# A change to a kernel

A Trainium2 kernel in Tile. Each change is traced through the code before it is run; then its result is given, and at the end why.

## The inputs

From the reference program:

~~~python
kernel_name = 'mk_conv_attn_hybrid_d4_conv_nhwc96_4543e3'
~~~

The reference program's inputs, by name, type and shape:

~~~text
x: float32 [4, 64, 64, 96]
L0_conv_in_proj_w: float32 [384, 96]
L0_conv_conv_w: float32 [192, 1, 3, 3]
L0_conv_conv_b: float32 [192]
L0_conv_x_proj_w: float32 [4, 38, 192]
L0_conv_dt_w: float32 [4, 192, 6]
L0_conv_dt_b: float32 [4, 192]
L0_conv_A_logs: float32 [768, 16]
L0_conv_Ds: float32 [768]
L0_conv_ln_w: float32 [192]
L0_conv_ln_b: float32 [192]
L0_conv_out_proj_w: float32 [96, 192]
L1_conv_in_proj_w: float32 [384, 96]
L1_conv_conv_w: float32 [192, 1, 3, 3]
L1_conv_conv_b: float32 [192]
L1_conv_x_proj_weight: float32 [4, 38, 192]
L1_conv_dt_projs_weight: float32 [4, 192, 6]
L1_conv_dt_projs_bias: float32 [4, 192]
L1_conv_A_logs: float32 [768, 16]
L1_conv_Ds: float32 [768]
L1_conv_ln_gamma: float32 [192]
L1_conv_ln_beta: float32 [192]
L1_conv_out_proj_w: float32 [96, 192]
L2_attn_Wqkv: float32 [96, 288]
L2_attn_bqkv: float32 [288]
L2_attn_Wff: float32 [96, 96]
L2_attn_bff: float32 [96]
L2_ffn_W1: float32 [384, 96]
L2_ffn_b1: float32 [384]
L2_ffn_W2: float32 [96, 384]
L2_ffn_b2: float32 [96]
L3_attn_Wqkv: float32 [96, 288]
L3_attn_bqkv: float32 [288]
L3_attn_Wff: float32 [96, 96]
L3_attn_bff: float32 [96]
L3_ffn_W1: float32 [384, 96]
L3_ffn_b1: float32 [384]
L3_ffn_W2: float32 [96, 384]
L3_ffn_b2: float32 [96]
~~~

## The kernel

This version passes the check below. Parts that the changes do not touch are left out, as marked.

~~~python
from contextlib import ExitStack
import concourse.bass as bass
import concourse.tile as tile
from concourse import mybir
from concourse.masks import make_identity
from concourse._compat import with_exitstack
F32 = mybir.dt.float32
F16 = mybir.dt.float16
BF16 = mybir.dt.bfloat16
F8 = mybir.dt.float8e5
AF = mybir.ActivationFunctionType
ALU = mybir.AluOpType
C = 96
D = 192
N = 16
R = 6
K = 4
HW = 64
L = HW * HW
T = 512
NT = L // T
TB = 1024
NTB = L // TB
J = 3
NG = 2
GN = N // NG
# ... lines 27 to 29 left out
def kernel_body(ctx: ExitStack, tc: tile.TileContext, ins, out, layers=(0, 1, 2, 3)):
    nc = tc.nc
    NB = out.shape[0]
    wp = ctx.enter_context(tc.tile_pool(name="wp", bufs=1))
    sp = ctx.enter_context(tc.tile_pool(name="sp", bufs=1))
    ps = ctx.enter_context(tc.tile_pool(name="ps", bufs=1, space=bass.MemoryType.PSUM))
    dr = ctx.enter_context(tc.tile_pool(name="dr", bufs=1, space=bass.MemoryType.DRAM))
    def st(shape, dtype, tag, bufs, name=None):
        return sp.tile(shape, dtype, tag=tag, name=name or tag, bufs=bufs)
    def psB():
        return ps.tile([128, TB], F32, tag="psB", name="psB", bufs=2)
    def psY():
        return ps.tile([128, TB], F32, tag="psY", name="psY", bufs=1)
    def psM(shape):
        return ps.tile(shape, F32, tag="psM", name="psM", bufs=2)
    def rep(shape, name):
        return st(shape, F32, "rep", 11, name)
    def flow(shape, name, dtype=F32):
        return st(shape, dtype, "flow", 6, name)
    def part(shape, name):
        return st(shape, F32, "part", 4, name)
    def wide(shape, name):
        return st(shape, F32, "wide", 4, name)
    def thin(shape, name):
        return st(shape, F32, "thin", 3, name)
    def small(shape, name, dtype=F32):
        return st(shape, dtype, name, 2, name)
    ident = wp.tile([128, 128], F32, tag="ident", name="ident")
# ... lines 58 to 63 stand in the diff
    nc.sync.dma_start(hmask, ins["c_hmask"])
    m32 = thin([128, 32], "m32")
    nc.vector.tensor_add(m32, ident[:, 0:32], ident[:, 32:64])
    nc.vector.tensor_add(m32, m32, ident[:, 64:96])
    nc.vector.tensor_add(m32, m32, ident[:, 96:128])
    sel = wp.tile([96, N, 128], BF16, tag="sel", name="sel")
    for i in range(2):
        for h in range(2):
            nc.vector.tensor_copy(
                sel[:, i::2, 64 * h : 64 * h + 64],
                m32[0:96, N * i + h : N * i + N : 2].unsqueeze(2).broadcast_to([96, N // 2, 64]),
            )
    ident8 = wp.tile([128, 128], F8, tag="ident8", name="ident8")
    nc.vector.tensor_copy(ident8, ident, saturate=False)
    fold = wp.tile([128, 64], F32, tag="fold", name="fold")
    nc.vector.tensor_add(fold, ident[:, 0:64], ident[:, 64:128])
    minus = wp.tile([96, 2 * N], BF16, tag="minus", name="minus")
    nc.vector.tensor_scalar_mul(minus, m32[0:96], -1.0)
    def per_channel(name, cols, src, tag):
        t = wp.tile([128, J, cols], F32, tag=tag, name=tag)
        for i in range(2):
            nc.sync.dma_start(t[64 * i : 64 * i + 64], src.rearrange("(j c) k -> c j k", c=64))
        return t
    def scan_weights(li):
        p = f"L{li}_"
        a = wp.tile([128, K, J, N // 2], F32, tag=p + "a", name=p + "a")
        for h in range(2):
            for k in range(K):
                for j in range(J):
                    nc.sync.dma_start(
                        a[64 * h : 64 * h + 64, k, j],
                        ins[p + "alog"][k].rearrange("(j c) (q h) -> h j c q", c=64, h=2)[h, j],
# ... lines 96 to 126 stand in the diff
        w1 = st([C, n, 4 * C], F8, "wz", 1, "w1q")
        b1f = st([128, n, 3], F32, "b1f", 1)
        held = st([128, n * (6 * C + 1) + n * 3 * C // 4], F32, "wf", 1, "pj")
        pj = held[:, 0 : n * (6 * C + 1)].rearrange("p (n c) -> p n c", n=n)
        w2 = held[:, n * (6 * C + 1) :].bitcast(F8).rearrange("p (n m c) -> p n m c", n=n, m=3)
        def quantized(q, src, shape):
            t = wide(shape, "wq")
            nc.sync.dma_start(t, src)
# ... lines 135 to 137 left out
        for a, li in enumerate(at):
            p = f"L{li}_"
            nc.sync.dma_start(pj[0:C, a, 0 : 2 * C], ins[p + "wqkv"][:, C:])
            nc.sync.dma_start(pj[C : C + 1, a, 0 : 2 * C], ins[p + "bqkv"][:, C:])
            nc.sync.dma_start(pj[0 : C + 1, a, 2 * C : 3 * C + 1], ins[p + "wqt"])
            nc.sync.dma_start(pj[0:C, a, 3 * C + 1 : 4 * C + 1], ins[p + "wff"])
            nc.sync.dma_start(pj[C : C + 1, a, 4 * C + 1 : 5 * C + 1], ins[p + "bff"])
            yield from quantized(w1[:, a], ins[p + "w1"], [C, 4 * C])
            yield from quantized(w2[:, a], ins[p + "w2"].rearrange("(m p) c -> p m c", p=128), [128, 3, C])
            b1 = small([128, 3], "b1q", F8)
            yield from quantized(b1, ins[p + "b1"], [128, 3])
            nc.vector.tensor_copy(b1f[:, a], b1)
            b2 = small([128, C], "b2q", F8)
            yield from quantized(b2, ins[p + "b2"].partition_broadcast(128), [128, C])
            nc.vector.tensor_copy(pj[:, a, 5 * C + 1 :], b2)
            W[li] = {"pj": pj[0 : C + 1, a], "w1": w1[:, a], "w2": w2[:, a], "b1f": b1f[:, a],
                     "b2f": pj[:, a, 5 * C + 1 :]}
    MORE = 2
    eps = wp.tile([128, 1], F32, tag="eps", name="eps")
# ... lines 157 to 170 stand in the diff
            pm = psM([C, 1])
            nc.tensor.matmul(pm, gmat, mv[:, 0:1], start=True, stop=True)
            yield True
            mean = small([C, 1], "gmean")
            nc.vector.tensor_copy(mean, pm)
            dev = small([C, 1], "gdev")
            nc.vector.tensor_sub(dev, mv[:, 0:1], mean)
            nc.vector.tensor_mul(dev, dev, dev)
            nc.vector.tensor_add(dev, dev, mv[:, 1:2])
            yield False
            pv = psM([C, 1])
            nc.tensor.matmul(pv, gmat, dev, start=True, stop=True)
            yield True
            t = small([C, 1], "grs")
            nc.vector.tensor_scalar_add(t, pv, 1e-5)
            scale = small([C, 1], f"gscale{i}")
            nc.gpsimd.tensor_tensor(scale, t, mhalf[0:C, 0:1], ALU.pow)
            yield False
# ... lines 189 to 194 stand in the diff
            for i in range(2):
                r0, r1 = t * rows - 1, (t + 1) * rows + 1
                lo, hi = max(r0, 0), min(r1, HW)
                pad = wide([C, rows + 2, HW + 2], "pad")
                nc.vector.memset(pad[:, :, 0:1], 0.0)
                nc.vector.memset(pad[:, :, HW + 1 : HW + 2], 0.0)
                if lo > r0:
                    nc.vector.memset(pad[:, 0, 1 : HW + 1], 0.0)
                if hi < r1:
                    nc.vector.memset(pad[:, rows + 1, 1 : HW + 1], 0.0)
                inner = pad[:, lo - r0 : hi - r0, 1 : HW + 1]
                nc.sync.dma_start(inner, xin[i][:, lo * HW : hi * HW].rearrange("p (r c) -> p r c", c=HW))
                pads.append((pad, inner))
            return pads
        coming = load(0)
        for t in range(NT):
            pads, coming = coming, None
# ... lines 212 to 215 left out
            for j in range(J):
                px = psM([128, T])
                for tap in range(9):
                    for i in range(2):
                        nc.tensor.matmul(
                            px[64 * i : 64 * i + 64], w["wf"][:, tap, 64 * j : 64 * j + 64],
# ... lines 222 to 225 left out
                xo = thin([128, T], "xo")
                nc.scalar.activation(xo, px, AF.Silu, bias=w["cb"][:, j, :])
                pz = psM([128, T])
                for i in range(2):
                    nc.tensor.matmul(
                        pz[64 * i : 64 * i + 64], w["wz"][:, 64 * j : 64 * j + 64],
                        pads[i][0][:, 1 : 1 + rows, 1 : 1 + HW], start=True, stop=True,
                    )
                zo = thin([128, T], "zo")
                nc.scalar.activation(zo, pz, AF.Silu)
                nc.sync.dma_start(xc[:, j, t * T : (t + 1) * T], xo)
                nc.sync.dma_start(zg[:, j, t * T : (t + 1) * T], zo)
                if j == J - 1 and t + 1 < NT:
                    coming = load(t + 1)
# ... lines 240 to 262 stand in the diff
                    c = slice(2 * q + i, 2 * q + i + 1)
                    nc.scalar.activation(
                        yt[:, q, i], pt[:, i].rearrange("p (j c) -> p j c", j=J), AF.Copy, accum_out=tot[:, c]
                    )
                c = slice(2 * q, 2 * q + 2)
                nc.scalar.activation(nmean[:, c], tot[:, c], AF.Copy, scale=-1.0 / D)
                for i in range(2):
                    c = slice(2 * q + i, 2 * q + i + 1)
                    nc.scalar.activation(
# ... lines 272 to 283 stand in the diff
                yield True
            statistics(1, pts)
            yield False
            var = small([128, 4], "yvar")
            nc.scalar.activation(var, dev, AF.Identity, bias=eps, scale=1.0 / D)
            nb, rstd = small([128, 4], "ynb"), small([128, 4], "yrstd")
            nc.gpsimd.tensor_tensor(rstd, var, mhalf[:, 0:4], ALU.pow)
            nc.gpsimd.tensor_mul(nb, nmean, rstd)
            yield False
            yield False
            def normalize(q):
                for i in range(2):
                    c = 2 * q + i
# ... lines 297 to 341 stand in the diff
                tt = t if k == 0 else NTB - 1 - t
                img = lambda v: v[:, tt * TB : (tt + 1) * TB]
                view = lambda v: v if k == 0 else v[:, ::-1]
                return img, [(view, lambda o: o)], lambda py, v: [
                    (py[:, s * T : (s + 1) * T], view(v)[:, s * T : (s + 1) * T]) for s in range(2)
                ]
            cols = TB // HW
            tt = t if k == 1 else NTB - 1 - t
            img = lambda v: v.rearrange("p (h w) -> p h w", w=HW)[:, :, tt * cols : (tt + 1) * cols]
# ... lines 351 to 353 left out
            return img, [(view, lambda o: o.rearrange("p (w h) -> p w h", h=HW))], lambda py, v: [
                (py[:, s * T : (s + 1) * T], view(v)[:, s * cols // 2 : (s + 1) * cols // 2]) for s in range(2)
            ]
        img = lambda v: v[:, t * TB : (t + 1) * TB]
        if k == 0:
            return img, [(lambda v: v, lambda o: o)], None
# ... lines 360 to 371 left out
        def resumed(py, v):
            v = v.rearrange("p (a i b j) -> p a b i j", i=s, j=s, b=HW // s)
            return [(py[:, a * TB // n : (a + 1) * TB // n], v[:, a]) for a in range(n)]
        return img, [by_row(r) for r in range(s)] if s < n else [by_band(a) for a in range(n)], resumed
    def imaged(li, k, v):
        return v.rearrange("p (h w) -> p h w", h=HW) if li == 0 and k in (1, 3) else v
    def prepare(ph, k, t):
        li = phases[ph][0]
        img, views, resumed = pieces(li, k, t)
        p = {"views": views, "img": img, "resumed": resumed, "dus": [None] * J, "deltas": [None] * J}
        xs, deltas = [], []
        halves = [slice(s * T, (s + 1) * T) for s in range(2)]
# ... lines 384 to 389 stand in the diff
                dtw = st([76, J, 128], F32, "dtw", 1)
                nc.sync.dma_start(dtw[64:76], ins[f"L{li}_dtw"][k])
                order[0] = (xp, dtw)
        def load(j):
            if k == 0:
                xs.append(st([128, TB], F32, "xs", 3))
                nc.sync.dma_start(xs[j], img(xcd[ph][:, j, :]))
                return
            r = imaged(li, k, st([128, TB], F32, "delta", 3, "xraw"))
            nc.sync.dma_start(r, img(xcd[ph][:, j, :]))
            raws.append(r)
        def permute(j):
            xs.append(st([128, TB], F32, "xs", 3))
            for src, dst in views:
                nc.scalar.copy(dst(xs[j]), src(raws[j]))
        def project(s, j):
            if j == 0:
                pps.append(psM([76, T]))
# ... lines 408 to 417 left out
        def cut(s, q):
            of = taken.pop(s) if q else pps[s][0 : 2 * N]
            nc.scalar.copy(p["parts"][32 * q : 32 * q + 32, halves[s]], of)
        def take(s, q):
            of = taken[s] = psM([2 * N, T])
            part = slice(0, 32 * q + 32)
# ... lines 424 to 441 left out
        def twice(key, j, i, h):
            if i == 0 and h == 0:
                p[key][j] = [st([128, TB], F32, "dup", 12, key[:-1]) for _ in range(2)]
            of = (deltas if key == "deltas" else xs)[j]
# ... lines 446 to 483 left out
    def spread(task):
        _, at, v, n = task
        r = reps[at, v, n] = rep([128, TB], "crep" if v else "brep")
        row = 2 * N * v + N * (n % 2) + n - n % 2
# ... lines 488 to 490 left out
        at, g, j, n = tiles[i]
# ... lines 492 to 499 left out
        at, g, j, n = tiles[i]
# ... lines 501 to 506 left out
    def decays(i, out):
        at, g, j, n = tiles[i]
        ph, k, t = blocks[at]
# ... lines 510 to 512 left out
    def product(i):
        at, g, j, n = tiles[i]
        if n not in POOL_N:
            nc.vector.tensor_mul(scanned[i][0], scanned[i][0], made[at]["dus"][j][n % 2])
    def scan(i):
        at, g, j, n = tiles[i]
        pb, f = scanned[i]
        c = j * N + n
        t = blocks[at][2]
        a, bu = (pb, f[:, 1:]) if n in POOL_N else (f[:, 1:], pb)
        nc.vector.tensor_tensor_scan(
            f[:, 1:], a, bu, 0.0 if t == 0 else states[at - 1][:, c : c + 1], ALU.mult, ALU.add
        )
        if t < NTB - 1:
            if at not in states:
                states[at] = st([128, J * N], F32, "state", 2)
            nc.scalar.copy(states[at][:, c : c + 1], f[:, TB : TB + 1])
    def weigh(i):
        at, g, j, n = tiles[i]
        f = scanned[i][1]
        nc.gpsimd.tensor_mul(f[:, 0:TB], f[:, 1:], reps[at, 1, n])
# ... lines 534 to 566 stand in the diff
        ph, k, t = blocks[at]
        py = sums.pop((at, g, j))
        if g < NG - 1:
            sums[at, j] = part([128, TB], "ysum")
            nc.scalar.copy(sums[at, j], py)
            return
        yb = imaged(phases[ph][0], k, part([128, TB], "ynew"))
        for src, dst in made[at]["views"]:
            nc.scalar.copy(src(yb), dst(py))
        nc.sync.dma_start(made[at]["img"](yd[ph][:, j, :]), yb)
    Q = TB // 128
    class Step:
        def __init__(self, engine, us, take=(), give=(), wait=(), mark=None, forks=()):
            self.engine, self.us, self.take, self.give = engine, us, take, give
            self.wait, self.mark, self.forks = wait, mark, forks
    def run(threads, pools):
        busy, marks = {}, {}
        pools = {tag: [[0.0, slot] for slot in slots] for tag, slots in pools.items()}
        state = [[0.0, order, thread, next(thread), {}] for order, thread in enumerate(threads)]
        def start(s):
            at, step = max(s[0], busy.get(s[3].engine, 0.0)), s[3]
            for m in step.wait:
                if m not in marks:
                    return None
                at = max(at, marks[m])
            for tag in step.take:
                if not pools[tag]:
                    return None
                at = max(at, min(free for free, _ in pools[tag]))
            return at
# ... lines 597 to 608 stand in the diff
                pools[tag].append([s[0], s[4].pop(tag)[1]])
            if step.mark:
                marks[step.mark] = s[0]
            state += [[s[0], s[1] + (m + 1) / 100, f, next(f), {}] for m, f in enumerate(step.forks)]
            try:
                s[3] = s[2].send(got[0] if len(got) == 1 else got)
# ... lines 615 to 632 stand in the diff
        tn = to if ones else to[:, 3, 0 : Q * C].rearrange("p (q c) -> p q c", c=C)
        if ones:
            nc.gpsimd.memset(tn[:, :, C : C + 1], 1.0)
        nc.scalar.activation(nb, tot, AF.Copy, scale=-0.5)
        for q in range(Q):
            nc.scalar.activation(
# ... lines 639 to 645 stand in the diff
                pn[:, q * 128 : (q + 1) * 128], tn[:, q, :], ident if ones else ident8, start=True, stop=True
            )
        return to, pn
    def gram(b, li, t, xt, pg):
# ... lines 650 to 656 stand in the diff
        if (b, li) not in begun:
            begun.add((b, li))
            nc.vector.tensor_copy(grams[b], pg)
        else:
            nc.vector.tensor_add(grams[b], pg, grams[b])
        return tT
    def attention(b, pg):
        for li in ends:
            pj, g = W[li]["pj"], None
# ... lines 666 to 670 left out
            yield Step("PE", 0.4, take=("G",), wait=[("gram", b, li, t) for t in range(NTB)])
            p = product(C + 1, grams[b], wk)
            yield Step("ACT", 0.3)
            gk = small([C + 1, C], "gm")
            nc.scalar.copy(gk, p)
            yield Step("PE", 0.4)
            p = product(C, wv, gk)
            yield Step("DVE", 0.3)
            vk = small([C + 1, C], "gm")[0:C]
            nc.vector.tensor_mul(vk, p, hmask)
            yield Step("PE", 0.4)
            p = product(C, vk, wo)
            yield Step("ACT", 0.3)
            nc.scalar.copy(out[0:C, 0:C], p)
            yield Step("PE", 0.4)
            p = product(C + 1, wq, out[:, 0:C])
            yield Step("ACT", 0.3, give=("G",), mark=("mm", b, li))
            nc.scalar.copy(mixed[b], p)
    def attended(b, li, xt, tT):
# ... lines 690 to 701 stand in the diff
        yield Step("DVE", 1.25, give=("psB",))
        tq, hq = quants[0:C, 0], quants[:, 1:]
        nc.vector.tensor_copy(tq, pn, saturate=False)
        def hidden(m):
            ph = yield Step("PE", 0.7, take=("psB",))
            for h in range(2):
                hh = slice(h * T, (h + 1) * T)
# ... lines 709 to 721 stand in the diff
                for m in range(3):
                    nc.tensor.matmul(
                        pz[:, q, 0:C], hq[:, m, a * 128 : (a + 1) * 128], w["w2"][:, m, :],
                        start=(m == 0), stop=(m == 2),
                    )
            o16 = yield Step("ACT", 0.5, take=("o16",), give=(tag,), mark=("o", *key, h))
# ... lines 728 to 736 stand in the diff
        yield Step(None, 0.0, wait=[("x", *key, h) for h in range(2)])
    def quarter(b, t, pg):
        fresh = [("tail", 4 * t + 3)] if b >= NB - 2 else []
        xt = yield Step(None, 4.0, take=("xt",), wait=fresh)
        nc.sync.dma_start(xt, xtd[b][t * TB : (t + 1) * TB].rearrange("(a p) c -> p a c", p=128))
        for m, li in enumerate(ends):
            if m == 0:
                tT = yield from gram(b, li, t, xt, pg)
            yield from attended(b, li, xt, tT)
            yield from feed_forward((b, li, t), W[li], xt)
            if m + 1 < len(ends):
                tT = yield from gram(b, ends[m + 1], t, xt, pg)
        yield Step(None, 3.0, give=("xt",))
        nc.sync.dma_start(out[b, t * TB : (t + 1) * TB].rearrange("(a p) c -> p a c", p=128), xt)
    def late(m, banks={}):
        if m not in banks:
            banks[m] = psM([128, T])
        return banks[m]
# ... lines 755 to 757 left out
    pairs = NB // 2
    last = max(li for li in layers if li < 2)
    phases = [(li, pair) for li in (0, 1) if li in layers for pair in range(pairs)]
    xcd, zgd, yd = (
        [dr.tile([128, J, L], F32, tag=f"{n}{ph}", name=f"{n}{ph}") for ph in range(len(phases))]
        for n in ("xcd", "zgd", "yd")
    )
    xd = {(li, b): dr.tile([C, L], F32, tag=f"xd{li}{b}", name=f"xd{li}{b}") for li in (0, 1) for b in range(NB)}
    xtd = [dr.tile([L, C], F32, tag=f"xtd{b}", name=f"xtd{b}") for b in range(NB)]
    xof = {b: ins["x"][b] for b in range(NB)}
    xins = []
    for li, pair in phases:
        two = (2 * pair, 2 * pair + 1)
        xins.append([xof[b] for b in two])
        xof.update({b: xd[li, b] for b in two})
    done, ready = [[0] for _ in phases], [0]
    cw, tw = {}, {}
    def conv(ph):
        li = phases[ph][0]
        if li not in cw:
            cw[li] = conv_weights(li)
# ... lines 779 to 791 stand in the diff
            yield from convs[0]
        if ph + 1 < len(phases) and ph == 0:
            yield from conv(1)
        if ph > 0:
            yield from tail(ph - 1)
            if ph + 1 < len(phases):
                yield from conv(ph + 1)
        if ph + 1 == len(phases):
            yield from mlp_weights()
            yield from tail(ph, range(rest))
    blocks = [(ph, k, t) for ph in range(len(phases)) for k in range(K) for t in range(NTB)]
    tiles = [(at, g, j, n) for at in range(len(blocks)) for g in range(NG) for j in range(J)
             for n in range(g * GN, (g + 1) * GN)]
    per = NG * J * GN
    made, reps, sums, states, scanned, order = {}, {}, {}, {}, {}, [None]
    end = len(tiles)
    now, rest = [0], (L - TB) // 256
    with tc.manual_schedule(engines=MANUAL):
        convs = [conv(0)]
# ... lines 811 to 816 stand in the diff
        aside, holds, todo = None, False, {}
        def advance():
            nonlocal aside, holds
            holds = next(aside, None) if aside is not None else None
            if holds is None:
                aside = None
        rows = [row for at in range(len(blocks)) for g in range(NG) for row in rows_of(at, g)]
        for i in range(-9, end + 4):
            while rows and rows[0][0] <= i:
                spread(rows.pop(0))
            if 0 <= i + 7 < end and tiles[i + 7][1] == 0 and tiles[i + 7][3] == 0:
                recall(i + 7)
            if 0 <= i + 2 < end:
                begin(i + 2)
            if 0 <= i - 3 < end and tiles[i - 3][3] % GN == GN - 1:
                flush(i - 3)
            if 0 <= i - 2 < end and tiles[i - 2][3] % 2:
# ... lines 834 to 874 left out
        def remaining():
            nonlocal aside
            t = 0
            while t < L // 256:
# ... lines 879 to 882 left out
                if aside is None:
                    aside = tail(len(phases) - 1, range(rest, L // 256))
                advance()
        bank = psY()
        pg = bank[0 : C + 1, 0 : C + 1]
        def several(n, shape, dtype, tag, bufs, name):
            return [st(shape, dtype, tag, bufs, name) for _ in range(n)]
        spare = flow([128, TB], "spare")
        pools = {
            "xt": several(12, [128, Q, C], F32, "dup", 12, "xt") + several(4, [128, Q, C], F32, "part", 4, "xt"),
            "tT": several(11, [C + 1, TB], F32, "rep", 11, "tT") + several(5, [C + 1, TB], F32, "flow", 6, "tT"),
            "tn": several(3, [128, Q, C + 1], F32, "delta", 3, "tn"),
            "quants": several(3, [128, 4, TB], F8, "xs", 3, "quants"),
            "h16": several(2, [128, TB], F16, "spB", 2, "h16"),
            "stats": [spare[:, 96 * m : 96 * m + 96] for m in range(6)],
            "o16": [spare[:, 576 + 192 * m : 768 + 192 * m].bitcast(F16).rearrange("p (q c) -> p q c", c=C) for m in range(2)],
            "psB": [psB(), psB()], "psM": [0, 1], "G": [None], "O": [bank[:, T:]],
        }
# ... lines 901 to 907 stand in the diff
    x = np.asarray(inputs["x"])
    a["x"] = x.transpose(0, 3, 1, 2).reshape(x.shape[0], C, L)
    names = {
        0: ("x_proj_w", "dt_w", "dt_b", "ln_w", "ln_b"),
        1: ("x_proj_weight", "dt_projs_weight", "dt_projs_bias", "ln_gamma", "ln_beta"),
    }
    for li, (xp, dtw, dtb, lnw, lnb) in names.items():
        g = {k: np.asarray(inputs[f"L{li}_conv_{k}"]) for k in
             ("in_proj_w", "conv_w", "conv_b", xp, dtw, dtb, "A_logs", "Ds", lnw, lnb, "out_proj_w")}
        p = f"L{li}_"
        a[p + "win"] = g["in_proj_w"].T
        a[p + "cw"] = g["conv_w"].reshape(D, 9).T
        a[p + "cb"] = g["conv_b"].reshape(D, 1)
        px, pd = g[xp].reshape(K, R + 2 * N, J, 64), g[dtw].reshape(K, J, 64, R)
        both = np.zeros((K, 128, J, 76), np.float32)
        back = np.zeros((K, 12, J, 128), np.float32)
        for i in range(2):
            half = slice(64 * i, 64 * i + 64)
# ... lines 926 to 936 left out
    for li in (2, 3):
# ... lines 938 to 954 left out
def build(a, layers=(0, 1, 2, 3)):
# ... lines 956 to 965 left out
        kernel_body(tc, aps, out, layers=layers)
# ... lines 967 to 973 left out
~~~

## The check

Each version is built for the chip and then run in the instruction-level simulator with its race detector on. The run must end, and the outputs must be finite and agree with the reference within bounds. A version can fail by a data race, a semaphore race, a deadlock, NaN or inf, wrong values, a read of memory that it has not written, or a refusal by the build. The simulator fills memory that was never written with NaN and refuses most reads of bytes that still belong to an earlier tile. Tile gives a tile its slot at its first write; tiles of one tag take their slots in the order in which the code first writes them, while other ready work may be reordered; a deadlock over slots is found when the kernel is built.

## Change 1, to the kernel above

~~~diff
--- before.py
+++ after.py
@@ -58,6 +58,8 @@
     make_identity(nc, ident)
     mhalf = wp.tile([128, 32], F32, tag="mhalf", name="mhalf")
     nc.vector.memset(mhalf, -0.5)
+    fourth = wp.tile([128, 8], F32, tag="fourth", name="fourth")
+    nc.vector.memset(fourth, 0.25)
     gmat = wp.tile([C, C], F32, tag="gmat", name="gmat")
     nc.sync.dma_start(gmat, ins["c_gmat"])
     hmask = wp.tile([C, C], F32, tag="hmask", name="hmask")
@@ -96,31 +98,33 @@
                     )
         nc.scalar.activation(a, a, AF.Exp)
         nc.vector.tensor_scalar_mul(a, a, -1.0)
-        return {"a": a, "dtb": per_channel("dtb", K, ins[p + "dtb"], p + "dtb")}
-    W = {li: scan_weights(li) for li in layers if li < 2}
+        return {"a": a, "dtb": per_channel("dtb", K, ins[p + "dtb"], p + "dtb"),
+                "ds": per_channel("ds", K, ins[p + "ds"], p + "ds")}
+    W = {}
     def conv_weights(li):
         p = f"L{li}_"
         w = {"cb": per_channel("cb", 1, ins[p + "cb"], p + "cb")}
         wf = w["wf"] = st([C, 9, D], F32, "wf", 1)
         nc.sync.dma_start(wf, ins[p + "cw"].partition_broadcast(C))
-        wx = thin([C, D], "wx")
+        wx = st([C, D], F32, "wx", 1)
         nc.sync.dma_start(wx, ins[p + "win"][:, 0:D])
-        nc.vector.tensor_mul(wf, wf, wx.unsqueeze(1).broadcast_to([C, 9, D]))
         wz = w["wz"] = st([C, D], F32, "wz", 1)
         nc.sync.dma_start(wz, ins[p + "win"][:, D:])
+        w["join"] = lambda: nc.vector.tensor_mul(wf, wf, wx.unsqueeze(1).broadcast_to([C, 9, D]))
         return w
+    def skips(li):
+        dsum = small([128, J, 1], "dsum")
+        nc.vector.reduce_sum(dsum, W[li]["ds"], axis=mybir.AxisListType.X)
+        dg = W[li]["dg"] = st([128, J, 128], F32, "dg", 1)
+        for j in range(J):
+            nc.scalar.activation(dg[:, j, :], ident, AF.Copy, scale=dsum[:, j, :])
     def tail_weights(li):
         p = f"L{li}_"
-        lnw, lnb, ds = (per_channel(n, m, ins[p + n], p + n) for n, m in (("lnw", 1), ("lnb", 1), ("ds", K)))
+        lnw, lnb = (per_channel(n, 1, ins[p + n], p + n) for n in ("lnw", "lnb"))
         ow = st([128, J, C], F32, "w1", 1, "ow")
-        dsum = small([128, J, 1], "dsum")
-        dg = st([128, J, 128], F32, "dg", 1)
         for i in range(2):
             nc.sync.dma_start(ow[64 * i : 64 * i + 64], ins[p + "ow"].rearrange("(j c) o -> c j o", c=64))
-        nc.vector.reduce_sum(dsum, ds, axis=mybir.AxisListType.X)
-        for j in range(J):
-            nc.vector.tensor_scalar_mul(dg[:, j, :], ident, dsum[:, j, :])
-        return {"ow": ow, "lnw": lnw, "lnb": lnb, "dg": dg}
+        return {"ow": ow, "lnw": lnw, "lnb": lnb}
     def mlp_weights():
         at = [li for li in layers if li >= 2]
         n = max(len(at), 1)
@@ -157,14 +161,21 @@
     nc.vector.memset(eps, 1e-5)
     def conv_pieces(w, xin, xc, zg, done):
         norms = []
+        def part_of(n):
+            xb = wide([C, T], "xb")
+            nc.sync.dma_start(xb, xin[n // NT][:, n % NT * T : (n % NT + 1) * T])
+            return xb
+        xbs = [part_of(n) for n in range(3)]
+        yield False
+        yield False
         for i in range(2):
             stats = small([C, NT, 6], "gst")
             for t in range(NT):
-                xb = thin([C, T], "xb")
-                nc.sync.dma_start(xb, xin[i][:, t * T : (t + 1) * T])
                 if t:
                     yield False
-                nc.vector.bn_stats(stats[:, t, :], xb)
+                nc.vector.bn_stats(stats[:, t, :], xbs.pop(0))
+                if i * NT + t + 3 < 2 * NT:
+                    xbs.append(part_of(i * NT + t + 3))
             mv = small([C, 2], "gmv")
             nc.vector.bn_aggr(mv, stats)
             yield False
@@ -189,6 +200,8 @@
             shift = small([C, 1], f"gshift{i}")
             nc.vector.scalar_tensor_tensor(shift, mean, -1.0, scale, ALU.mult, ALU.mult)
             norms.append((scale, shift))
+        if "join" in w:
+            w.pop("join")()
         rows = T // HW
         def load(t):
             pads = []
@@ -240,23 +253,30 @@
                 if j == J - 1:
                     done[0] += 1
                 yield False
-    def tail_pieces(w, units, y, xc, zg, xin, xout, tokens, wide=wide, thin=thin, psM=psM):
+    def tail_pieces(w, units, y, zg, xin, xout, tokens):
         U = 256
+        def load(t):
+            tt = slice(t * U, (t + 1) * U)
+            yu, zu = (wide([128, J, U], n) for n in ("yu", "zu"))
+            nc.sync.dma_start(yu, y[:, :, tt])
+            nc.sync.dma_start(zu, zg[:, :, tt])
+            return yu, zu
+        coming = None
         for t in units:
-            while t * U >= flushed(y):
+            tt = slice(t * U, (t + 1) * U)
+            if coming is None:
+                while t * U >= flushed(y):
+                    yield False
+                coming = load(t)
                 yield False
-            tt = slice(t * U, (t + 1) * U)
-            yu, xu, yt, zu = (wide([128, J, U], n) for n in ("yu", "xu", "yt", "zu"))
+                yield False
+            (yu, zu), coming = coming, None
+            yt = wide([128, J, U], "yt")
             yt = yt.rearrange("p j (q c) -> p (j q c)", q=2).rearrange("p (q i j c) -> p q i j c", q=2, i=2, j=J)
             yn = yu.rearrange("p j c -> p (j c)").rearrange("p (q j i c) -> p q j i c", q=2, j=J, i=2)
-            nc.sync.dma_start(yu, y[:, :, tt])
-            nc.sync.dma_start(xu, xc[:, :, tt])
-            nc.sync.dma_start(zu, zg[:, :, tt])
             xr = st([C, 2, U], F32, "xr", 1)
             for i in range(2):
                 nc.sync.dma_start(xr[:, i, :], xin[i][:, tt])
-            yield False
-            yield False
             tot, nmean, dev = (small([128, 4], n) for n in ("ytot", "ynm", "ydev"))
             def statistics(q, pt):
                 for i in range(2):
@@ -272,12 +292,11 @@
                         pt[:, i], pt[:, i], AF.Square, bias=nmean[:, c], accum_out=dev[:, c]
                     )
             for q in range(2):
-                tok = slice(q * 128, (q + 1) * 128)
                 pt = psM([128, 2, D])
                 for j in range(J):
-                    o = pt[:, :, 64 * j : 64 * j + 64]
-                    nc.tensor.matmul(o, yu[:, j, tok], ident, start=True, stop=False)
-                    nc.tensor.matmul(o, xu[:, j, tok], w["dg"][:, j, :], start=False, stop=True)
+                    nc.tensor.matmul(
+                        pt[:, :, 64 * j : 64 * j + 64], yu[:, j, q * 128 : (q + 1) * 128], ident, start=True, stop=True
+                    )
                 if q:
                     statistics(0, pts)
                 pts = pt
@@ -297,45 +316,66 @@
                     nc.scalar.activation(
                         yn[:, q, :, i, :], yt[:, q, i], AF.Identity, bias=nb[:, c : c + 1], scale=rstd[:, c : c + 1]
                     )
-            normalize(0)
-            yield False
-            for q in range(2):
-                tok = slice(q * 128, (q + 1) * 128)
-                at = slice(t * U + q * 128, t * U + (q + 1) * 128)
+            def back(q):
                 pn = psM([128, J, 128])
                 for j in range(J):
                     nc.tensor.transpose(pn[:, j, :], yn[:, q, j].rearrange("p i c -> p (i c)"), ident)
-                yield True
+                return pn
+            def scaled(pn):
                 for j in range(J):
                     nc.scalar.activation(
                         pn[:, j, :], pn[:, j, :], AF.Identity, bias=w["lnb"][:, j, :], scale=w["lnw"][:, j, :]
                     )
-                yield True
-                yield True
-                gt = thin([128, J, 128], "gt")
-                nc.vector.tensor_mul(gt, pn, zu[:, :, tok])
-                if q == 0:
-                    normalize(1)
-                yield True
-                xo = thin([128, 2, C] if tokens else [C, 2, 128], "xn")
-                pos = [None, None]
+            def gate(q, pn):
+                g = zu[:, :, q * 128 : (q + 1) * 128]
+                nc.vector.tensor_mul(g, pn, g)
+            normalize(0)
+            yield False
+            pn0 = back(0)
+            normalize(1)
+            yield True
+            scaled(pn0)
+            pn1 = back(1)
+            yield True
+            scaled(pn1)
+            yield True
+            gate(0, pn0)
+            n = units.index(t) + 1
+            if n < len(units) and units[n] * U < flushed(y):
+                coming = load(units[n])
+            yield True
+            gate(1, pn1)
+            yield True
+            if tokens:
+                po = psM([128, 2, 2, 128])
+                xo = thin([128, 2, 2, C], "xn")
                 for i in range(2):
                     half = slice(64 * i, 64 * i + 64)
-                    po = pos[i] = psM([128, C] if tokens else [C, 128])
-                    if tokens:
-                        nc.tensor.matmul(po, xr[:, i, tok], ident[0:C, 0:C], start=True, stop=False)
-                    else:
-                        nc.tensor.matmul(po, ident[0:C, 0:C], xr[:, i, tok], start=True, stop=False)
+                    for q in range(2):
+                        tok = slice(q * 128, (q + 1) * 128)
+                        o = po[:, i, q, 0:C]
+                        nc.tensor.matmul(o, xr[:, i, tok], ident[0:C, 0:C], start=True, stop=False)
+                        for j in range(J):
+                            nc.tensor.matmul(o, zu[half, j, tok], w["ow"][half, j, :], start=False, stop=(j == J - 1))
+                    yield True
+                nc.scalar.copy(xo, po[:, :, :, 0:C])
+                for i in range(2):
+                    nc.sync.dma_start(xout[i][tt].rearrange("(q p) c -> p q c", p=128), xo[:, i])
+                ready[0] = t + 1
+            else:
+                xo = thin([C, 2, U], "xn")
+                pos = []
+                for i in range(2):
+                    half = slice(64 * i, 64 * i + 64)
+                    pos.append(psM([C, U]))
+                    nc.tensor.matmul(pos[i], ident[0:C, 0:C], xr[:, i, :], start=True, stop=False)
                     for j in range(J):
-                        g, o = gt[half, j, :], w["ow"][half, j, :]
-                        g, o = (g, o) if tokens else (o, g)
-                        nc.tensor.matmul(po, g, o, start=False, stop=(j == J - 1))
-                yield True
+                        nc.tensor.matmul(pos[i], w["ow"][half, j, :], zu[half, j, :], start=False, stop=(j == J - 1))
+                    yield True
                 for i in range(2):
                     nc.scalar.copy(xo[:, i, :], pos[i])
-                    nc.sync.dma_start(xout[i][at] if tokens else xout[i][:, at], xo[:, i, :])
-            if tokens:
-                ready[0] = t + 1
+                    nc.sync.dma_start(xout[i][:, tt], xo[:, i, :])
+            yield False
     def pieces(li, k, t):
         if li == 0:
             if k in (0, 2):
@@ -384,6 +424,10 @@
         raws, pps, rests, pds = [], [], [], []
         taken = {}
         def weights():
+            if li not in W:
+                W[li] = scan_weights(li)
+            if t == 0 and k == 0 and "dg" not in W[li]:
+                skips(li)
             if t == 0:
                 xp = st([128, J, 76], F32, "xp", 1)
                 nc.sync.dma_start(xp, ins[f"L{li}_xp"][k])
@@ -534,33 +578,31 @@
     def recall(i):
         at, g, j, n = tiles[i]
         ph, k, t = blocks[at]
-        if k:
-            sums[at, j] = imaged(phases[ph][0], k, part([128, TB], "yold"))
-            nc.sync.dma_start(sums[at, j], made[at]["img"](yd[ph][:, j, :]))
+        sums[at, j] = imaged(phases[ph][0], k, part([128, TB], "yold"))
+        nc.sync.dma_start(sums[at, j], made[at]["img"]((yd if k else xcd)[ph][:, j, :]))
     def resume(i):
         at, g, j, n = tiles[i]
+        ph, k, t = blocks[at]
         py = sums[at, g, j] = psY()
-        if g == 0 and blocks[at][1] == 0:
-            return
         old = sums.pop((at, j))
-        if g == 0:
+        of = W[phases[ph][0]]["dg"][:, j, :] if g == 0 and k == 0 else ident
+        if g == 0 and k:
             parts = made[at]["resumed"](py, old)
         else:
             parts = [(py[:, s * T : (s + 1) * T], old[:, s * T : (s + 1) * T]) for s in range(2)]
         banks = len(parts) * T // TB
         for m, (o, v) in enumerate(parts):
-            nc.tensor.matmul(o, ident, v, start=(m % banks == 0), stop=False)
+            nc.tensor.matmul(o, of, v, start=(m % banks == 0), stop=False)
     def gather(i):
         at, g, j, n = tiles[i]
         py = sums[at, g, j]
         two = [scanned.pop(e)[1] for e in (i - 1, i)]
-        fresh = g == 0 and blocks[at][1] == 0 and n == 1
         for s in range(2):
             ss = slice(s * T, (s + 1) * T)
             for e in range(2):
                 nc.tensor.matmul(
                     py[64 * e : 64 * e + 64, ss], fold, two[e][:, ss],
-                    start=fresh, stop=(n == g * GN + GN - 1),
+                    start=False, stop=(n == g * GN + GN - 1),
                 )
     def flush(i):
         at, g, j, n = tiles[i]
@@ -597,12 +639,17 @@
         while state:
             at, _, s = min((a, s[1], s) for s in state if (a := start(s)) is not None)
             step, got = s[3], []
+            cand=[('engine:'+str(step.engine), busy.get(step.engine,0.0))]+[('tag:'+t, min(f for f,_ in pools[t])) for t in step.take]+[('mark:'+str(m[0]), marks[m]) for m in step.wait]
+            w=max(cand,key=lambda x:x[1])
+            R=run.__dict__.setdefault('R',{})
+            if w[1]>s[0]: R[w[0]]=R.get(w[0],0)+w[1]-s[0]
+            S=run.__dict__.setdefault('S',{}); S[step.engine]=S.get(step.engine,0)+step.us; run.end=at
             for tag in step.take:
                 got.append(min(pools[tag], key=lambda slot: slot[0]))
                 pools[tag].remove(got[-1])
                 s[4][tag] = got[-1]
             got = [slot[1] for slot in got]
-            s[0] = at + step.us + 0.15
+            s[0] = at + step.us + (0.4 if step.engine == "PE" else 0.15)
             if step.engine:
                 busy[step.engine] = at + step.us
             for tag in step.give:
@@ -615,18 +662,19 @@
             except StopIteration:
                 state.remove(s)
     def normed(xt, ones):
-        held = yield Step("DVE", 3.1, take=("stats",))
+        held = yield Step("DVE", 2.0, take=("stats",))
         ts = held[:, 0 : 6 * Q].rearrange("p (q h s) -> p q h s", h=2, s=3)
         for q in range(Q):
             nc.vector.bn_stats(ts[:, q].rearrange("p h s -> p (h s)"), xt[:, q, :])
+        yield Step("POOL", 3.4)
         dif, tot, dev, rs, rstd, nb = (held[:, m * Q : m * Q + Q] for m in range(6, 12))
-        nc.vector.tensor_sub(dif, ts[:, :, 0, 1], ts[:, :, 1, 1])
-        nc.vector.tensor_add(tot, ts[:, :, 0, 1], ts[:, :, 1, 1])
-        nc.vector.tensor_add(dev, ts[:, :, 0, 2], ts[:, :, 1, 2])
-        nc.vector.scalar_tensor_tensor(dif, dif, C / 4, dif, ALU.mult, ALU.mult)
-        nc.vector.tensor_add(dev, dev, dif)
-        nc.vector.tensor_scalar(rs, dev, 1.0 / C, 1e-5, ALU.mult, ALU.add)
-        yield Step("POOL", 1.9)
+        nc.gpsimd.tensor_sub(dif, ts[:, :, 0, 1], ts[:, :, 1, 1])
+        nc.gpsimd.tensor_add(tot, ts[:, :, 0, 1], ts[:, :, 1, 1])
+        nc.gpsimd.tensor_add(dev, ts[:, :, 0, 2], ts[:, :, 1, 2])
+        nc.gpsimd.tensor_mul(dif, dif, dif)
+        nc.gpsimd.tensor_scalar(dev, dev, 1.0 / C, 1e-5, ALU.mult, ALU.add)
+        nc.gpsimd.tensor_mul(dif, dif, fourth[:, 0:Q])
+        nc.gpsimd.tensor_add(rs, dev, dif)
         nc.gpsimd.tensor_tensor(rstd, rs, mhalf[:, 0:Q], ALU.pow)
         nc.gpsimd.tensor_mul(tot, tot, rstd)
         to = yield Step("ACT", 3.9, take=("tn",) if ones else ("quants",))
@@ -639,7 +687,7 @@
                 tn[:, q, 0:C], xt[:, q, :], AF.Identity, bias=nb[:, q : q + 1], scale=rstd[:, q : q + 1],
                 **({} if ones else {"saturate": False})
             )
-        pn = yield Step("PE", 2.9 if ones else 1.2, take=("psB",), give=("stats",))
+        pn = yield Step("PE", 1.5 if ones else 1.0, take=("psB",), give=("stats",))
         pn = pn[0 : C + ones]
         for q in range(Q):
             nc.tensor.matmul(
@@ -650,7 +698,7 @@
         tn, pn = yield from normed(xt, 1)
         tT = yield Step("ACT", 1.0, take=("tT",), give=("psB",))
         nc.scalar.copy(tT, pn)
-        yield Step("PE", 2.2, take=("G",), give=("tn",))
+        yield Step("PE", 1.1, take=("G",), give=("tn",))
         for q in range(Q):
             nc.tensor.matmul(pg, tn[:, q, :], tn[:, q, :], start=(q == 0), stop=(q == Q - 1))
         yield Step("DVE", 0.3, give=("G",), mark=("gram", b, li, t))
@@ -690,12 +738,12 @@
         tag, n = ("psB", Q) if b < NB - 2 else ("psM", Q // 2)
         yield Step(None, 0.0, wait=(("mm", b, li),))
         for a in range(0, Q, n):
-            po = yield Step("PE", 0.28 * n, take=(tag,), give=("tT",) if a + n == Q else ())
+            po = yield Step("PE", 0.18 * n, take=(tag,), give=("tT",) if a + n == Q else ())
             po = (po if n == Q else late(po)).rearrange("p (q c) -> p q c", c=128)
             for q in range(n):
                 o = (a + q) * 128
                 nc.tensor.matmul(po[:, q, 0:C], tT[:, o : o + 128], mixed[b], start=True, stop=True)
-            yield Step("DVE", 1.0 if n == Q else 0.6, give=(tag,))
+            yield Step("DVE", 1.0 if n == Q else 0.65, give=(tag,))
             nc.vector.tensor_add(xt[:, a : a + n, :], po[:, :, 0:C], xt[:, a : a + n, :])
     def feed_forward(key, w, xt):
         quants, pn = yield from normed(xt, 0)
@@ -709,13 +757,13 @@
                 nc.tensor.matmul(ph[:, hh], w["w1"][:, m * 128 : (m + 1) * 128], tq[:, hh], start=True, stop=True)
             h16 = yield Step("ACT", 1.0, take=("h16",), give=("psB",))
             nc.scalar.copy(h16, ph)
-            yield Step("POOL", 1.2)
-            nc.gpsimd.tensor_scalar(h16, h16, w["b1f"][:, m : m + 1], 0.0, ALU.add, ALU.max)
-            yield Step("DVE", 0.75, give=("h16",), mark=("hq", *key, m))
+            yield Step("DVE", 0.6)
+            nc.vector.tensor_scalar(h16, h16, w["b1f"][:, m : m + 1], 0.0, ALU.add, ALU.max)
+            yield Step("DVE", 0.9, give=("h16",), mark=("hq", *key, m))
             nc.vector.tensor_copy(hq[:, m, :], h16, saturate=False)
         def outer(h):
             tag = "O" if key[0] < NB - 2 else "psM"
-            pz = yield Step("PE", 1.3, take=(tag,))
+            pz = yield Step("PE", 1.0, take=(tag,))
             pz = (pz if tag == "O" else late(pz)).rearrange("p (q c) -> p q c", c=128)
             for q in range(4):
                 a = 4 * h + q
@@ -728,9 +776,9 @@
             nc.scalar.copy(o16, pz[:, :, 0:C])
             yield Step("POOL", 0.95)
             nc.gpsimd.tensor_add(o16, o16, w["b2f"].unsqueeze(1).broadcast_to([128, 4, C]))
-            yield Step("DVE", 0.6, give=("o16",), mark=("x", *key, h))
+            yield Step("POOL", 0.95, give=("o16",), mark=("x", *key, h))
             xb = xt[:, 4 * h : 4 * h + 4, :]
-            nc.vector.tensor_add(xb, o16, xb)
+            nc.gpsimd.tensor_add(xb, o16, xb)
         yield Step(None, 0.0, forks=[hidden(m) for m in range(3)])
         yield Step(None, 0.0, wait=[("hq", *key, m) for m in range(3)], forks=[outer(h) for h in range(2)])
         yield Step(None, 0.0, give=("quants",), wait=[("o", *key, h) for h in range(2)])
@@ -779,13 +827,13 @@
         yield from conv_pieces(cw[li], xins[ph], xcd[ph], zgd[ph], done[ph])
     def flushed(y):
         return L if y is not yd[-1] else max(0, (now[0] - 8) // per - (len(blocks) - NTB)) * TB
-    def tail(ph, units=range(L // 256), **slots):
+    def tail(ph, units=range(L // 256)):
         li, pair = phases[ph]
         if li not in tw:
             tw[li] = tail_weights(li)
         yield from tail_pieces(
-            tw[li], units, yd[ph], xcd[ph], zgd[ph], xins[ph],
-            [xtd[2 * pair + i] if li == last else xd[li, 2 * pair + i] for i in range(2)], li == last, **slots
+            tw[li], units, yd[ph], zgd[ph], xins[ph],
+            [xtd[2 * pair + i] if li == last else xd[li, 2 * pair + i] for i in range(2)], li == last
         )
     def behind(ph):
         if ph == 0:
@@ -811,6 +859,8 @@
         while done[0][0] < TB // T:
             next(convs[0])
         made[0], plan, kept = prepare(*blocks[0])
+        if len(phases) > pairs:
+            W[phases[-1][0]] = scan_weights(phases[-1][0])
         for place in sorted(plan):
             for what, *arg in plan[place]:
                 what(*arg)
@@ -901,7 +951,7 @@
         threads = [remaining()]
         for b in range(NB):
             threads += [quarter(b, t, pg) for t in range(NTB)] + [attention(b, pg)]
-        run(threads, pools)
+        run(threads, pools); print('END', round(run.end,1), {k:round(v) for k,v in run.S.items()}, {k:round(v) for k,v in run.R.items()})
 def lay_out(inputs):
     import numpy as np
     a = {}
~~~

### Trace

Step 1. Hunks in order.
- `fourth`: new wp tile [128, 8], memset to 0.25.
- `scan_weights` also loads `ds`, and `W` starts empty. `wx` gets its own tag (bufs 1), the `wf` product becomes `w["join"]`, and `skips` builds `dsum` and `dg`. `tail_weights` loses both.
- `conv_pieces`: three `xb` tiles ahead in tag wide, two more yields, join after norms.
- `tail_pieces`: no `xu`, prefetch of `yu`/`zu`, gating inside `zu`, one psM tile per token unit or two [C, 256] tiles otherwise.
- `weights()` fills W and calls `skips`. `recall`, `resume` and `gather` seed psY from `xcd` times `dg` at k = 0.
- `run`: timing statistics, and a PE latency of 0.4.
- `normed`, `gram`, `attended`, `hidden`, `outer`: costs change, and some operations change engine.
- `tail` drops `**slots`. `W[phases[-1][0]]` is filled before the first plan. A print is added.

Step 2. `fourth` is read as `fourth[:, 0:Q]` with Q = 1024/128 = 8, exactly its width. Its memset is emitted at the top, so the bytes are written before any read.

Step 3. Does every read of W find a key? `W[0]` is set by `weights()` and `W[1]` right after `prepare(*blocks[0])`. The printed part of `prepare` does not touch W before `weights()`. Its later helpers are left out, so an eager W lookup there cannot be excluded. `skips(li)` runs where t == 0 and k == 0, after `scan_weights`, so `ds` has its DMA first. For phase 1 of layer 0 the test `"dg" not in W[li]` keeps the old tile. At the first layer 1 block the new `dg` takes the single slot. The last readers of the old one are the k = 0 resumes of the preceding phase, three directions earlier. No cycle there.

Step 4. `skips` operands: `reduce_sum` over [128, 3, 4] into [128, 3, 1] along X is a legal free-axis reduction. The activation takes SBUF `ident` and `scale=dsum[:, j, :]`, a [128, 1] pointer. The Trainium skill's ScalarE page allows scale as an immediate or a per-partition pointer.

Step 5. conv weights. `wf` and `wx` are loaded, and the join is emitted after both norms and before `load(0)` and the convolution matmuls. The second conv of a layer uses the same dict, where `"join" in w` is false, so nothing is multiplied twice. `wx` has one slot. Layer 1's `wx` comes after layer 0's join, so it finds the slot releasable.

Step 6. xb tiles in wide (4 slots). n = 0, 1, 2 are loaded first. At each trip `xbs.pop(0)` is read by bn_stats, then tile n + 3 is loaded if below 16. First trip: 0 read, 3 loaded. Trip i = 0, t = 7: 7 read, 10 loaded. Trip i = 1, t = 4: 12 read, 15 loaded. Trips 13 to 15 load nothing. `part_of(8)` gives xin[1], column 0, as it should. At most three tiles are live, and pads come after all of them are read. `behind` runs tails and convs one after another, so no second user of wide overlaps.

Step 7. Tail in wide. Unit 0: yu0, zu0 and yt0 fill three slots. At the prefetch yu1 takes the fourth. Does zu1 have to wait for something emitted later? The last readers of yu0 are the transposes in `back(1)`, already emitted, and the last reader of yt0 is `normalize(1)`, also emitted. yt1 is written after unit 0's output matmuls, the last readers of zu0. The steady state fits in the four slots. In the final unit of a range `n < len(units)` is false and nothing is left loaded. If the next unit is not yet flushed, `coming` stays None and the ordinary loop loads it later. Thus no stale `yd` is read: the prefetch tests `units[n] * U < flushed(y)`, the negation of the wait loop.

Step 8. PSUM use in the tail. pt is [128, 2, 192] = 384 fp32. Each j now has one start=True, stop=True matmul. Clearing the bank's bits does not disturb finished columns, since only bits are cleared (the Trainium skill's PSUM page). pn0 and pn1 take the two psM slots. `scaled(pn0)` runs on ACT while PE fills pn1, in another bank. `po` is 2·2·128 = 512 fp32, exactly one 2 KiB bank. Each (i, q) group ends with stop before the next starts, so no open group is cleared. po's slot belonged to a pn whose gate is emitted already. In the other branch two [C, 256] tiles follow both gates. The holds stay True until the copies, and a False comes only after them. As before, the first allocation after a False is single, then a held second.

Step 9. Gate: `tensor_mul(g, pn, g)` has one PSUM input, one SBUF input, and output over its own input, the same pattern element for element. The matmuls read `zu[half, j, tok]` after both gates. Shapes: lhsT [64, 128] with ow [64, 96] gives [128, 96] = o. Otherwise ow [64, 96] with zu [64, 256] gives [96, 256]. xo [128, 2, 2, 96] is copied whole, and `xout[i][tt]` with (q p) c gives [128, 2, 96]. Token order agrees with q·128 + p.

Step 10. Skip term. Formerly xc·sum(ds) was added in the tail. Now the seed at g = 0, k = 0 is `dg` times xcd. For k = 0 both layers use an identity view, so image order is scan order and halves s map directly. The value is flushed into yd, and later directions add through ident. It is counted once: g = 1 and k > 0 use ident. parts = 2, so banks = 1 and both matmuls start their own bank over 128 partitions. All quadrant bits are therefore set and `start=False` in `gather` accumulates.

Step 11. Is xcd written before `recall`? It is issued at the earliest seven tiles before the block, when the block's own projection has needed the same xcd columns. `made[at]` is already read at that place for k > 0. Part slots now follow the k > 0 pattern of yold, ysum and ynew, four slots. psY is now first written in `resume`, after the earlier flush, so the single slot does not close a loop.

Step 12. `run`. `start(s)` was not None, so every `pools[t]` is non-empty and every mark exists. Engine None is found by `busy.get` with its default. `run.R`, `run.S` and `run.end` exist after one trip. The times alter emission order and which slot of a pool a step takes. Can `late` hold both psM banks while `remaining` still allocates some? `late` follows mark ("mm", b, li), which needs gram of t = 3, which waits for ("tail", 15). `ready[0] = 16` is set after the final unit's last psM use. The only thing left is `yield False`, so the new order cannot deadlock there.

Step 13. `normed`: the old value was (dev + dif²·C/4)/C + eps, the new one dev/C + eps + dif²·0.25. With C = 96 they are equal. All operands are SBUF, legal on GpSimd, and each core reads its own partitions. `hidden` moves add and max onto DVE with an fp32 pointer. `outer` adds SBUF fp16 to fp32 on GpSimd. The cross-engine order between them comes from tile tracking.

Step 14. `tail` without `**slots`: the two printed callers pass only units. Space: wx adds 768 bytes and fourth 32, and thin and wide keep their maxima (2048 and 3072 bytes). The total cannot be formed from the printed lines.

Step 15. No fault follows from the printed lines. The riskiest new access is the prefetched `zu1` in tag wide, closed by `pn1 = back(1)` standing before `coming = load(units[n])`. Remaining doubt lies in the space total and in the unseen plan helpers that read W. The forecast is a pass.

Verdict before the run: it passes the check (chance of passing: 83 in 100).

### Result

The version failed with a data race.

~~~text
PsumBankConflict: PSUM bank conflict (core 0): PE WRITE(psM_39955) and the earlier PE WRITE(psM_39955) both use PSUM bank 0, partitions 0-31, and nothing orders them: the earlier instruction is PE instruction #15476 and engine PE is only synchronized with PE instructions through #15452. PSUM collision: two Tensor Engine matmuls from different row tiles (stationary operands at SBUF partitions 0 and 64, tiling mode 64x128) write the same PSUM bank quadrant (partitions 0-127 and 0-127) without ordering. The PE array runs different row tiles of one tiling mode concurrently; on trn2 this is NRT error 1004 (PSUM_COLLISION) at 4 or more fp32 columns per matmul and silently wrong sums at 1-2 columns.
Prior Instruction I-39964 :  PE Matmult out=[dt.float32@psM_39955_set+128:[[512, 128], [1, 96]]] in=[dt.float32@ow_39736_set+192:[[288, 64], [1, 96]], dt.float32@zu_39740_set+640:[[768, 64], [1, 128]]] start_tensor_calc=False stop_tensor_calc=True tile_size=(64, 128) tile_position=(0, 0) 
Current Instruction I-39966 :  PE Matmult out=[dt.float32@psM_39955_set+256:[[512, 128], [1, 96]]] in=[dt.float32@ow_39736_set+18432:[[288, 64], [1, 96]], dt.float32@zu_39740_set+49152:[[768, 64], [1, 128]]] start_tensor_calc=False stop_tensor_calc=False tile_size=(64, 128) tile_position=(64, 0) 
~~~

## Trying a fix

Two TensorE writes to one bank, #15476 being the earlier, have no ordering: PE is synchronized only through #15452. The earlier I-39964 writes psM+128 from zu+640 = 2·256+128: i = 0, q = 1, j = 2, row tile 0. I-39966 writes psM+256 from zu+49152 = 64·768: i = 1, q = 0, j = 0, row tile 64. The change's `po = psM([128, 2, 2, 128])` puts both `half` values in one bank; before, each i had its own `pos[i]`. Disjoint columns and closed groups do not help, and neither does the hold between the two i. Its own bank for each of these two K = 64 row tiles, or a completion wait or an explicit drain between them, would cure it. One psM tile per i, holding both q, restores the former separation, as the other branch already does. The printed K = 96 and K = 128 products show no second such pair.

~~~diff
--- before.py
+++ after.py
@@ -348,17 +348,18 @@
             yield True
             if tokens:
-                po = psM([128, 2, 2, 128])
+                pos = []
                 xo = thin([128, 2, 2, C], "xn")
                 for i in range(2):
                     half = slice(64 * i, 64 * i + 64)
+                    pos.append(psM([128, 2, 128]))
                     for q in range(2):
                         tok = slice(q * 128, (q + 1) * 128)
-                        o = po[:, i, q, 0:C]
+                        o = pos[i][:, q, 0:C]
                         nc.tensor.matmul(o, xr[:, i, tok], ident[0:C, 0:C], start=True, stop=False)
                         for j in range(J):
                             nc.tensor.matmul(o, zu[half, j, tok], w["ow"][half, j, :], start=False, stop=(j == J - 1))
                     yield True
-                nc.scalar.copy(xo, po[:, :, :, 0:C])
                 for i in range(2):
+                    nc.scalar.copy(xo[:, i], pos[i][:, :, 0:C])
                     nc.sync.dma_start(xout[i][tt].rearrange("(q p) c -> p q c", p=128), xo[:, i])
                 ready[0] = t + 1
~~~

Each psM tile now receives `zu` products from one row tile only, and reuse of its bank waits for the ACT copy. The two tiles fill both psM slots, whose former tiles pn0 and pn1 were read by gates already emitted; the True yields hold them as in the other branch. No tile grows beyond 2 KiB. The remaining risk is a later fault, in the closing `run` part or in left-out lines, that this race hid. Chance of passing: 84 in 100.

The patched version passed the check.

The run confirms that one psM tile per i removes the reported conflict and that no later fault stops the check; the patched version was not run on a chip. The patch cures the fault: the two row tiles now write different banks. It gives up the single-bank output and the one joint copy into `xo`, and a unit's output now holds both psM slots. The skip seeding, the prefetch and the engine moves stay.

## Why change 1 failed

The deciding rule is in the message, and the Trainium skill's PSUM page agrees: different row tiles may not write one bank × quadrant at the same time, even at disjoint columns. Before the change `po = pos[i] = psM(...)` gave each i, and so each row tile, its own bank. A chip may be exposed too: the page reports error 1004 at four or more fp32 columns, and these matmuls write 96. Whether the intervening `xr` matmul would keep this pair apart on silicon was not run.

The trace in hindsight. Step 8 missed the fault. Its sentence "Each (i, q) group ends with stop before the next starts, so no open group is cleared" is true, but it tests only the `has_written` bits, and the step took closed groups as enough for one bank. Step 9 wrote down `zu[half, j, tok]` with K = 64 but did not ask which rows of the array each `half` uses.

The diff itself showed the danger. The removed code allocated a psM tile inside the loop over i, and the new non-token branch keeps `pos.append(psM([C, U]))`. The token branch dropped that separation. The PSUM page's warning on row tiles, set beside `half`, gives the failure before any run.

Step 15 then carried the error on: "No fault follows from the printed lines" was false, and it named the prefetched `zu1` as the riskiest access instead of `po`. Step 14 miscounted: three calls of `tail` are printed, and `tail(ph - 1)` passes no units. None of them passes slots, so this had no part in the failure. Steps 7 and 10 hold: the patched version keeps the prefetch and the skip seeding and passed.

To carry over. When a change merges outputs that had separate PSUM tiles into one bank, note the start partition and K of each matmul's operands: matmuls from different row tiles, such as the K = 64 ones starting at 0 and at 64 here, must not write one bank × quadrant at the same time, even when their columns are disjoint. Separate banks, or a real wait between them, keep them apart.
